# A change to a kernel

A Trainium2 kernel in raw Bass. Each change is traced through the code before it is run; then its result is given, and at the end why.

## The inputs

From the reference program:

~~~python
kernel_name = 'mk_prb_d2_jaxref_r8_6604c0'
~~~

The reference program's inputs, by name, type and shape:

~~~text
L0_attn_x: float32 [16, 512, 128]
L0_attn_W: float32 [128, 128]
L0_attn_k_norm_w: float32 [8]
L0_attn_o_norm_w: float32 [128]
L0_attn_o_norm_b: float32 [128]
L0_attn_eta_raw: float32 [16]
L0_attn_lam_logit: float32 [16]
L0_ffn_w1_w: float32 [512, 128]
L0_ffn_w1_s: float32 [512]
L0_ffn_w2_w: float32 [512, 128]
L0_ffn_w2_s: float32 [512]
L0_ffn_h1_w: float32 [512, 512]
L0_ffn_h1_s: float32 [512]
L0_ffn_h2_w: float32 [512, 512]
L0_ffn_h2_s: float32 [512]
L0_ffn_w3_w: float32 [128, 512]
L0_ffn_w3_s: float32 [128]
L1_attn_Wq: float32 [128, 128]
L1_attn_bq: float32 [128]
L1_attn_Wk: float32 [128, 128]
L1_attn_bk: float32 [128]
L1_attn_Wv: float32 [128, 128]
L1_attn_bv: float32 [128]
L1_attn_Wo: float32 [128, 128]
L1_attn_bo: float32 [128]
L1_attn_gamma: float32 [16]
L1_ffn_W: float32 [128, 128]
L1_ffn_b: float32 [128]
L1_ffn_V_r: float32 [128, 32]
L1_ffn_C: float32 [128, 32]
~~~

## The kernel

This version passes the check below. Parts that the changes do not touch are left out, as marked.

~~~python
import concourse.bass as bass
from concourse import mybir
from contextlib import ExitStack
F32 = mybir.dt.float32
F32R = mybir.dt.float32r
I32 = mybir.dt.int32
ALU = mybir.AluOpType
ACT = mybir.ActivationFunctionType
AX = mybir.AxisListType
B, L, D = 16, 512, 128
H, DH = 16, 8
HID = 512
P = 128
NT = L // P
NB = HID // P
RANK = 32
# ... lines 17 to 23 stand in the diff
W1, W2, H1, H2, W3 = 0, NB, 2 * NB, 2 * NB + NB * NB, 2 * NB + 2 * NB * NB
NW = W3 + NB
def build(nc, io, out):
    scr = {}
    for name in ("xnT", "P", "K", "R", "fac", "W", "ffnT"):
        rows = B + 1 if name in ("xnT", "ffnT") else B
        scr[name] = nc.dram_tensor("scratch_" + name, [rows, P, L], F32).ap()
    with ExitStack() as ctx:
        c = constants(nc, ctx)
        setup(nc, io, c)
# ... lines 34 to 38 left out
def constants(nc, ctx):
    c = Tiles()
    def sb(name, shape, dt=F32):
        return ctx.enter_context(nc.sbuf_tensor(name, shape, dt))
    c.ident = sb("ident", [P, P])
    c.head_ones = sb("head_ones", [P, P])
    c.tri = sb("tri", [P, P])
    c.w_hi = sb("w_hi", [P, NW, P], F32R)
    c.w_lo = sb("w_lo", [P, NW, P], F32R)
    c.ws_t = sb("ws_t", [P, P])
# ... lines 49 to 55 left out
    c.knw = sb("knw", [P, 1])
    c.gate = sb("gate", [P, 1])
    c.pfac = sb("pfac", [P, BLK])
    c.kfac = sb("kfac", [P, BLK])
# ... lines 60 to 65 left out
    c.eps_rms = sb("eps_rms", [P, 1])
    c.flag = sb("flag", [1, 1], I32)
    return c
def setup(nc, io, c):
    ctx = ExitStack()
    with ctx:
        def sb(name, shape, dt=F32):
            return ctx.enter_context(nc.sbuf_tensor(name, shape, dt))
        def sem(name):
            return ctx.enter_context(nc.semaphore(name))
# ... lines 76 to 81 left out
        par = sb("par", [P, 4])
# ... lines 83 to 86 left out
        peaks = sb("peaks", [P, NW // NB])
        peak = sb("peak", [P, 1])
        ftmp = sb("ftmp", [1, 2])
        ps = [ctx.enter_context(nc.psum_tensor(f"ps_set{i}", [P, 4, P], F32)) for i in range(2)]
        ps_s = ctx.enter_context(nc.psum_tensor("ps_small", [P, 4, P], F32))
        ps_d = ctx.enter_context(nc.psum_tensor("ps_dec", [P, 4, P], F32))
# ... lines 93 to 96 left out
        hi_done = sem("s_hi")
        lo_done = sem("s_lo")
# ... lines 99 to 111 left out
        NG = len(groups)
        loads = []
        def add(dst, src):
            loads.append((dst, src))
# ... lines 116 to 120 left out
        for n, name in enumerate(("L0_attn_W", "L1_attn_Wq", "L1_attn_Wk", "L1_attn_Wv", "L1_attn_Wo", "L1_ffn_W")):
            add(nats[:, n, :], io[name])
        add(natr[:, 0, :], io["L1_ffn_V_r"])
        add(natr[:, 1, :], io["L1_ffn_C"])
        for dst, name in ((c.s1, "L0_ffn_w1_s"), (c.s2, "L0_ffn_w2_s"), (c.t1, "L0_ffn_h1_s"), (c.t2, "L0_ffn_h2_s")):
            add(dst[:, :], io[name].rearrange("(o p) -> p o", p=P))
        add(c.s3[:, :], io["L0_ffn_w3_s"].rearrange("(p o) -> p o", o=1))
        for n, name in enumerate(("L1_attn_bq", "L1_attn_bk", "L1_attn_bv")):
            add(c.b_second[:, n * P:(n + 1) * P], io[name].partition_broadcast(P))
        add(c.b_second[:, 3 * P:4 * P], io["L1_attn_bo"].partition_broadcast(P))
# ... lines 131 to 143 stand in the diff
            def _(sp):
                for dst, src in loads[0::2]:
                    sp.dma_start(dst, src).then_inc(loaded, 16)
            @block.gpsimd
            def _(pool):
                pool.memset(c.ident[:, :], 0.0).then_inc(pool_chain, 1)
                pool.memset(c.head_ones[:, :], 1.0).then_inc(pool_chain, 1)
                pool.memset(c.tri[:, :], 1.0).then_inc(pool_chain, 1)
                pool.memset(c.eps_ln[:, :], LN_EPS)
                pool.memset(c.eps_rms[:, :], F32_EPS).then_inc(pool_chain, 1)
# ... lines 154 to 159 left out
                pool.affine_select(out=heads, in_=heads, compare_op=ALU.is_ge, fill=0.0,
                                   base=0, pattern=[[-DH, H], [0, DH]], channel_multiplier=1).then_inc(pool_chain, 1)
                pool.wait_ge(pool_chain, 5)
                pool.affine_select(out=heads, in_=heads, compare_op=ALU.is_ge, fill=0.0,
                                   base=DH - 1, pattern=[[DH, H], [0, DH]], channel_multiplier=-1).then_inc(const_done, 1)
            @block.tensor
            def _(pe):
                pe.wait_ge(const_done, 1)
                pe.wait_ge(loaded, NL)
                for g, blocks in enumerate(groups):
                    if g >= 2:
                        pe.wait_ge(lo_done, g - 1)
                    for n, b in enumerate(blocks):
                        last = nc.tensor.transpose(ps[g % 2][:, n, :], b, c.ident[:, :])
                    last.then_inc(tr_done, 1)
                for n in range(4):
                    last = nc.tensor.transpose(ps_s[:, n, :], nats[:, n, :], c.ident[:, :])
                last.then_inc(small_tr, 1)
# ... lines 178 to 180 left out
                nc.tensor.transpose(ps_s[0:RANK, 2, :], natr[:, 1, :], c.ident[:, :]).then_inc(small_tr, 1)
# ... lines 182 to 185 left out
                for n in range(NT):
                    last = nc.tensor.transpose(ps_d[:, n, :], dec_t[:, n * P:(n + 1) * P], c.ident[:, :])
# ... lines 188 to 192 left out
            def _(act):
# ... lines 194 to 199 left out
                for g in range(NG):
                    act.wait_ge(tr_done, g + 1)
                    act.activation(c.w_hi[:, NB * g:NB * g + NB, :], ps[g % 2][:, :, :], ACT.Copy).then_inc(hi_done, 1)
                act.wait_ge(small_tr, 1)
                act.activation(c.ws_t[:, :], ps_s[:, 0, :], ACT.Copy).then_inc(small_cp, 1)
                act.activation(c.w_second[:, 0:3 * P].rearrange("p (n k) -> p n k", n=3), ps_s[:, 1:4, :], ACT.Copy).then_inc(small_cp, 1)
                act.wait_ge(small_tr, 2)
                act.activation(c.wo_t[:, :], ps_s[:, 0, :], ACT.Copy).then_inc(small_cp, 1)
                act.activation(vr_t[:, :, :], ps_s[0:RANK, 1:3, :], ACT.Copy).then_inc(small_cp, 1)
# ... lines 209 to 213 left out
            def _(dve):
                chain = [0]
                def link(ins):
                    chain[0] += 1
                    ins.then_inc(vec, 1)
                    dve.wait_ge(vec, chain[0])
# ... lines 220 to 226 left out
                link(dve.tensor_scalar(work[:, 7:8], work[:, 3:4], -1.0, 1.0, ALU.mult, ALU.add))
                link(dve.tensor_tensor(work[:, 8:9], work[:, 7:8], work[:, 1:2], ALU.mult))
                link(dve.tensor_scalar(c.gate[:, :], work[:, 8:9], 1.0 / DH, None, ALU.mult))
                link(dve.memset(c.kfac[:, 3:4], 1.0))
                link(dve.tensor_scalar(c.pfac[:, 0:1], c.gate[:, :], work[:, 3:4], None, ALU.mult))
                for i in range(1, BLK):
                    link(dve.tensor_scalar(c.pfac[:, i:i + 1], c.pfac[:, i - 1:i], work[:, 3:4], None, ALU.mult))
                    link(dve.tensor_scalar(c.kfac[:, 3 - i:4 - i], c.kfac[:, 4 - i:5 - i], work[:, 3:4], None, ALU.mult))
                link(dve.tensor_tensor(work[:, 9:10], work[:, 4:5], work[:, 4:5], ALU.mult))
                link(dve.tensor_tensor(c.lam4[:, :], work[:, 9:10], work[:, 9:10], ALU.mult))
# ... lines 237 to 476 stand in the diff
    BPS = L // BLK // SLOTS
    BSEG = SEG // BLK
    SPS = BSEG // BPS
    NSEG = L // SEG
    with ctx:
        def sb(name, shape, dt=F32):
            return ctx.enter_context(nc.sbuf_tensor(name, shape, dt))
        def sem(name):
            return ctx.enter_context(nc.semaphore(name))
# ... lines 486 to 515 left out
        x_in = sem("f_x_in")
# ... lines 517 to 528 left out
        with nc.Block() as block:
            @block.sync
            def _(sp):
                def load(seg, u):
                    sp.wait_ge(seg_done, seg + 1)
                    for tile, name in ((seg_p, "P"), (seg_k, "K"), (seg_r, "R")):
                        for g in range(G):
                            sp.dma_start(tile[u][:, g, :, :], over_groups(name)[:, g, :, bass.ds(seg * SEG, SEG)]
                                         ).then_inc(seg_in[u], 16)
                def store(seg, u):
                    sp.wait_ge(seg_done, seg + 3)
                    for g in range(G):
                        sp.dma_start(over_groups("W")[:, g, :, bass.ds(seg * SEG, SEG)], seg_w[u][:, g, :, :]
                                     ).then_inc(w_out[u], 16)
# ... lines 543 to 553 left out
            def _(dve):
# ... lines 555 to 560 left out
                with dve.Fori(0, NSEG // 2) as it:
                    for u in range(2):
                        dve.wait_ge(seg_in[u], it * (48 * G) + 48 * G)
                        dve.wait_ge(w_out[u], it * (16 * G) + 16 * G)
                        for b in range(BSEG):
                            blk = it * (2 * BSEG) + (u * BSEG + b)
                            t = slice(b * BLK, b * BLK + BLK)
                            par = b % 2
# ... lines 569 to 733 left out
            def _(pe):
# ... lines 735 to 761 left out
                def first(slot, o):
# ... lines 763 to 771 left out
                pe.sem_inc(hl_ok, NB)
                pe.wait_ge(ready, 1)
                with pe.Fori(0, SLOTS) as slot:
                    gates(slot, 0)
                    gates(slot, 1)
                    second(slot, 0)
                    second(slot, 1)
                    gates(slot, 2)
                    gates(slot, 3)
                    second(slot, 2)
                    second(slot, 3)
                    for o in range(NB):
                        first(slot, o)
                    output(slot)
# ... lines 786 to 804 stand in the diff
    HEADS = H // 2
    with ctx:
        def sb(name, shape):
            return ctx.enter_context(nc.sbuf_tensor("l1_" + name, shape, F32))
        def pb(name):
            return ctx.enter_context(nc.psum_tensor("l1_" + name, [P, NT, P], F32))
        def sem(name):
            return ctx.enter_context(nc.semaphore("l1_" + name))
        def two(name, shape):
            return [sb(name + "0", shape), sb(name + "1", shape)]
        tile = [P, NT, P]
        x_in, f_in = two("x_in", tile), two("f_in", [P, L])
        w_in, fac_in = two("w_in", [P, L]), two("fac_in", [P, L])
        y_t = sb("y_t", [P, L])
        stats = sb("stats", [P, NT, 6])
# ... lines 820 to 823 left out
        yn, yw, xf, xn = sb("yn", tile), sb("yw", tile), sb("xf", tile), sb("xn", tile)
        x1 = two("x1", tile)
        x1b = two("x1b", tile)
        xnT = sb("xnT", tile)
# ... lines 828 to 836 left out
        ps_y, ps_x, ps_q, ps_o, ps_m, ps_kv = pb("ps_y"), pb("ps_x"), pb("ps_q"), pb("ps_o"), pb("ps_m"), pb("ps_kv")
        ps_s = ctx.enter_context(nc.psum_tensor("l1_ps_s", [P, 2, HW], F32))
        in_ok = [sem("in_ok0"), sem("in_ok1")]
        y_ok, y_tr, f_tr = sem("y_ok"), sem("y_tr"), sem("f_tr")
        stat, aggregating, st1, st2 = sem("stat"), sem("aggregating"), sem("st1"), sem("st2")
# ... lines 842 to 844 left out
        xn_ok, x_tr, xT_ok = sem("xn_ok"), sem("x_tr"), sem("xT_ok")
        qkv_mm, qkv_ok, qd_ok, q_tr, qT_ok = sem("qkv_mm"), sem("qkv_ok"), sem("qd_ok"), sem("q_tr"), sem("qT_ok")
        kv_ok, tri_mm, qs_ok, o_ok = sem("kv_ok"), sem("tri_mm"), sem("qs_ok"), sem("o_ok")
        past_mm, past_ok, o_mm, oT_ok = sem("past_mm"), sem("past_ok"), sem("o_mm"), sem("oT_ok")
        out_mm, res_ok, stored = sem("out_mm"), sem("res_ok"), sem("stored")
        def walk(engine, step):
            def outside(k):
                step(*[Sequence(None, k + d) if 0 <= k + d < B else None for d in (-1, 0, 1, 2)])
            for k in (-2, -1, 0):
                outside(k)
            with engine.Fori(0, B // 2 - 2) as turn:
                for k in (1, 2):
# ... lines 857 to 865 stand in the diff
                def load(l):
                    by_token = io["L0_attn_x"][l.row(), :, :].rearrange("b (t p) d -> p (b t) d", p=P)
                    sp.dma_start(w_in[l.slot][:, :], scr["W"][l.row(), :, :].rearrange("b p t -> p (b t)")).then_inc(in_ok[l.slot], 16)
                    sp.dma_start(fac_in[l.slot][:, :], scr["fac"][l.row(), :, :].rearrange("b p t -> p (b t)")).then_inc(in_ok[l.slot], 16)
                    sp.dma_start(f_in[l.slot][:, :], scr["ffnT"][l.row(1), :, :].rearrange("b p t -> p (b t)")).then_inc(in_ok[l.slot], 16)
                    sp.dma_start(x_in[l.slot][:, :, :], by_token).then_inc(in_ok[l.slot], 16)
                load(Sequence(None, 0))
                load(Sequence(None, 1))
                with sp.Fori(0, B // 2 - 1) as turn:
                    for off in range(2):
                        sp.wait_ge(xf_ok, Sequence(turn, off).count(1, 1))
                        load(Sequence(turn, off + 2))
            @block.gpsimd
            def _(pool):
                def outputs(l):
                    pool.wait_ge(in_ok[l.slot], l.loads())
                    pool.wait_ge(y_tr, l.count(1, 1))
                    pool.tensor_tensor(y_t[:, :], w_in[l.slot][:, :], fac_in[l.slot][:, :], ALU.mult).then_inc(y_ok, 1)
                def weighted(l):
                    pool.wait_ge(yn_ok, l.count(1, 2))
                    pool.tensor_tensor(yw[:, :, :], yn[:, :, :], c.ow[:, :].unsqueeze(1).to_broadcast(tile), ALU.mult).then_inc(yw_ok, 1)
                def residual(l):
                    pool.wait_ge(xf_ok, l.count(1, 1))
                    pool.wait_ge(xn_ok, l.count(1, 1))
                    pool.wait_ge(yw_ok, l.count(1, 2))
                    pool.tensor_tensor(x1[l.slot][:, :, :], yw[:, :, :], xf[:, :, :], ALU.add).then_inc(x1_ok, 1)
                def straight(n):
# ... lines 893 to 895 left out
                    pool.tensor_tensor(x1b[n.slot][:, :, :], x1[n.slot][:, :, :], qkv[n.slot][:, :, 3 * P:4 * P], ALU.add).then_inc(x1b_ok, 1)
                def decayed(m, t):
                    pool.wait_ge(qkv_ok, m.count(NT, t + 2))
                    pool.tensor_tensor(qd[m.slot][:, t, :], qkv[m.slot][:, t, 0:P], c.dec[:, t, :], ALU.mult).then_inc(qd_ok, 1)
# ... lines 900 to 906 left out
                def step(f, n, m, l):
                    at(l, outputs)
                    at(n, outer, 2)
                    at(n, outer, 3)
                    at(n, straight)
                    at(l, weighted)
                    at(m, outer, 0)
                    at(l, residual)
                    at(m, decayed, 0)
                    at(m, decayed, 1)
                    at(m, outer, 1)
                    at(m, decayed, 2)
                    at(m, decayed, 3)
# ... lines 920 to 923 left out
            def _(act):
# ... lines 925 to 927 left out
                def norm1(l):
                    act.wait_ge(nm1_ok, l.count(1, 1))
                    act.wait_ge(yw_ok, l.count(1, 1))
                    for t in range(NT):
                        ins = act.activation(yn[:, t, :], ps_y[:, t, :], ACT.Identity, scale=rs1[:, t:t + 1], bias=nm1[:, t:t + 1])
# ... lines 933 to 936 left out
                def norm2(m):
                    act.wait_ge(nm2_ok, m.count(1, 1))
                    act.wait_ge(x_tr, m.count(1, 1))
                    for t in range(NT):
                        ins = act.activation(xn[:, t, :], x1[m.slot][:, t, :], ACT.Identity, scale=rs2[:, t:t + 1], bias=nm2[:, t:t + 1])
                    ins.then_inc(xn_ok, 1)
                def normed(m):
                    act.wait_ge(x_tr, m.count(1, 2))
                    act.wait_ge(qkv_mm, m.count(NT, 1))
                    act.activation(xnT[:, :, :], ps_x[:, :, :], ACT.Copy).then_inc(xT_ok, 1)
# ... lines 947 to 953 left out
                def store(f):
                    act.wait_ge(res_ok, f.count(1, 3))
                    act.dma_start(out[f.row(), :, :].rearrange("b (t p) d -> p (b t) d", p=P), res[:, :, :]).then_inc(stored, 16)
                def step(f, n, m, l):
                    at(m, norm2)
                    at(m, normed)
                    at(l, root1)
                    at(f, attended)
                    at(l, norm1)
                    at(l, root2)
                    at(f, store)
                    at(n, queries)
# ... lines 966 to 974 left out
                def statistics(l, src, mv, done, links):
                    for t in range(NT):
                        ins = dve.bn_stats(out=stats[:, t, :], in_=src[:, t, :])
                    ins.then_inc(stat, 1)
                    dve.wait_ge(stat, l.count(2, links))
                    dve.sem_inc(aggregating, 1)
                    for t in range(NT):
                        ins = dve.bn_aggr(out=mv[:, t, :], in_=stats[:, t:t + 1, :])
                    ins.then_inc(done, 1)
# ... lines 984 to 1028 left out
                def step(f, n, m, l):
                    at(m, scale2)
                    at(n, scores, 0)
                    at(n, state, 0)
                    at(l, stats1)
                    at(n, scores, 1)
                    at(n, state, 1)
                    at(m, project, 0)
                    at(l, scale1)
                    at(n, scores, 2)
                    at(n, state, 2)
                    at(l, branches)
                    at(m, project, 1)
                    at(n, scores, 3)
                    at(m, project, 2)
                    at(f, result)
                    at(l, stats2)
                    at(m, project, 3)
# ... lines 1047 to 1065 left out
                def normed(m):
                    pe.wait_ge(xn_ok, m.count(1, 3))
                    pe.wait_ge(xf_ok, m.count(1, 1))
                    for t in range(NT):
                        ins = nc.tensor.transpose(ps_x[:, t, :], xn[:, t, :], c.ident[:, :])
                    ins.then_inc(x_tr, 1)
# ... lines 1072 to 1143 left out
    arrays, io = {}, {}
# ... lines 1145 to 1147 left out
        io[name] = nc.dram_tensor(f"in_{name}_dram", a.shape, _mybir.dt.from_np(a.dtype), kind="ExternalInput").ap()
# ... lines 1149 to 1152 left out
~~~

## The check

Each version is built for the chip and then run in the instruction-level simulator with its race detector on. The run must end, and the outputs must be finite and agree with the reference within bounds. A version can fail by a data race, a semaphore race, a deadlock, NaN or inf, wrong values, a read of memory that it has not written, or a refusal by the build. The simulator fills memory that was never written with NaN and refuses most reads of bytes that still belong to an earlier tile. The race detector takes semaphore waits and drains, with what follows from them, as order. Queue order serves between TensorE's matmuls and transposes, except in the row-tile case below; on another engine it does not order a compute instruction's write after an earlier compute instruction's read, whatever the distance. It also counts as data races, when nothing orders them, two engines on one PSUM bank and 32-partition quadrant, reads included; two matmuls from different row tiles of one tiling mode into one bank and quadrant; and two Pool instructions in which different Q7 cores both read or both write the same 16 partitions, the cores being counted from each operand's start partition. A wait on an engine's compute instruction covers its earlier compute instructions. Most reads of SBUF or PSUM bytes last written under another tensor's name are refused, padding included.

## Change 1, to the kernel above

~~~diff
--- before.py
+++ after.py
@@ -17,7 +17,6 @@
 G = B * H // P
 BG = B // G
 BLK = 4
-PAIRS = BLK * (BLK - 1) // 2
 SEG = 64
 LN_EPS = 1e-5
 F32_EPS = 1.1920928955078125e-07
@@ -131,13 +130,10 @@
         add(bf[:, :], io["L1_ffn_b"].partition_broadcast(P))
         add(c.ow[:, :], io["L0_attn_o_norm_w"].partition_broadcast(P))
         add(c.ob[:, :], io["L0_attn_o_norm_b"].rearrange("(p o) -> p o", o=1))
-        by_head = lambda name: io[name].rearrange("(h o) -> h o", o=1)
-        for d in range(DH):
-            for n, name in enumerate(("L0_attn_lam_logit", "L0_attn_eta_raw", "L1_attn_gamma")):
-                add(par[d:P:DH, n:n + 1], by_head(name))
-            add(par[d * H:(d + 1) * H, 3:4], by_head("L0_attn_lam_logit"))
-        for h in range(H):
-            add(c.knw[h * DH:(h + 1) * DH, 0:1], io["L0_attn_k_norm_w"].rearrange("(d o) -> d o", o=1))
+        for n, name in enumerate(("L0_attn_lam_logit", "L0_attn_eta_raw", "L1_attn_gamma")):
+            add(par[:, n:n + 1], io[name].unsqueeze(1).to_broadcast([H, DH]))
+        add(par[:, 3:4], io["L0_attn_lam_logit"].unsqueeze(0).to_broadcast([BG, H]))
+        add(c.knw[:, :], io["L0_attn_k_norm_w"].unsqueeze(0).to_broadcast([H, DH]))
         NL = 16 * len(loads)
         with nc.allow_non_contiguous_dma(reason='a few hundred words of scales and per-head factors'), nc.Block() as block:
             @block.sync
@@ -237,240 +233,348 @@
                 dve.tensor_tensor_scan(dec_t[:, 1:L], par[:, 2:3].to_broadcast([P, L - 1]), ones[:, 0:L - 1], 1.0,
                                        ALU.mult, ALU.mult).then_inc(dec_ready, 1)
                 link(dve.tensor_tensor(c.b_second[:, 3 * P:4 * P], c.b_second[:, 3 * P:4 * P], bf[:, :], ALU.add))
+                def largest(g):
+                    return dve.tensor_reduce(peaks[:, g:g + 1], c.w_lo[:, NB * g:NB * g + NB, :].bitcast(F32), AX.XY, ALU.max,
+                                             apply_absolute_value=True)
                 for g in range(NG):
                     dve.wait_ge(hi_done, g + 1)
                     lo = c.w_lo[:, NB * g:NB * g + NB, :]
                     ins = dve.tensor_tensor(lo, ps[g % 2][:, :, :], c.w_hi[:, NB * g:NB * g + NB, :].bitcast(F32), ALU.subtract)
                     ins.then_inc(lo_done, 1)
-                    dve.wait_ge(lo_done, g + 1)
-                    link(dve.tensor_reduce(peaks[:, g:g + 1], lo.bitcast(F32), AX.XY, ALU.max, apply_absolute_value=True))
+                    if g > 0:
+                        dve.wait_ge(lo_done, g)
+                        largest(g - 1)
+                dve.wait_ge(lo_done, NG)
+                link(largest(NG - 1))
                 dve.tensor_reduce(peak[:, :], peaks[:, :], AX.X, ALU.max).then_inc(peak_done, 1)
                 dve.wait_ge(peak_tr, 1)
                 link(dve.tensor_reduce(ftmp[:, 0:1], ps[0][0:1, 0, :], AX.X, ALU.max))
                 link(dve.tensor_scalar(ftmp[:, 1:2], ftmp[:, 0:1], 0.0, None, ALU.is_gt))
                 dve.tensor_copy(c.flag[:, :], ftmp[:, 1:2])
+class Sequence:
+    def __init__(self, turn, off):
+        self.turn, self.off, self.slot = turn, off, off % 2
+    def count(self, each, more):
+        if self.turn is None:
+            return self.off * each + more
+        return self.turn * (2 * each) + (self.off * each + more)
+    def loads(self):
+        if self.turn is None:
+            return 64 * (self.off // 2 + 1)
+        return self.turn * 64 + 64 * (self.off // 2 + 1)
+    def stores(self):
+        if self.turn is None:
+            return 16 * (self.off // 2 + 1)
+        return self.turn * 16 + 16 * (self.off // 2 + 1)
+    def row(self, more=0):
+        return bass.ds(self.count(1, more), 1)
+def at(s, stage, *more):
+    if s is not None:
+        stage(s, *more)
 def prepare(nc, io, scr, c):
     ctx = ExitStack()
+    NBLK = L // BLK
+    SWEEPS = 2 * (BLK - 1)
     with ctx:
         def sb(name, shape, dt=F32):
-            return ctx.enter_context(nc.sbuf_tensor(name, shape, dt))
+            return ctx.enter_context(nc.sbuf_tensor("p_" + name, shape, dt))
         def sem(name):
-            return ctx.enter_context(nc.semaphore(name))
-        x_in = sb("p_x", [P, 2, NT, P])
-        stats = sb("p_stats", [P, NT, 6])
-        mv = sb("p_mv", [P, NT, 2])
-        std = sb("p_std", [P, NT])
-        rstd = sb("p_rstd", [P, NT])
-        xn = sb("p_xn", [P, NT, P])
-        xnT = sb("p_xnT", [P, L])
-        sq = sb("p_sq", [P, L])
-        rms = sb("p_rms", [P, L])
-        rrms = sb("p_rrms", [P, L])
-        kT = sb("p_kT", [P, L])
-        k2 = sb("p_k2", [P, L])
-        fac = sb("p_fac", [P, L])
-        kout = sb("p_kout", [P, L])
-        prod = sb("p_prod", [P, PAIRS, L // BLK])
-        coup = sb("p_coup", [P, PAIRS, L // BLK])
-        rp = sb("p_rp", [P, 2, L])
-        tmp_r = sb("p_tmp_r", [P, 3, L // BLK])
-        tmp_p = sb("p_tmp_p", [P, 3, L // BLK])
-        ps_x = ctx.enter_context(nc.psum_tensor("p_ps_x", [P, L], F32))
-        ps_s = ctx.enter_context(nc.psum_tensor("p_ps_s", [P, L], F32))
-        ps_q = ctx.enter_context(nc.psum_tensor("p_ps_q", [P, L], F32))
-        ps_k = ctx.enter_context(nc.psum_tensor("p_ps_k", [P, L], F32))
-        ps_n = ctx.enter_context(nc.psum_tensor("p_ps_n", [P, 8, L // BLK], F32))
-        x_ready = [sem(f"p_x_ready{u}") for u in range(2)]
-        x_free = sem("p_x_free")
-        stat = sem("p_stat")
-        aggregating = sem("p_aggregating")
-        std_ok = sem("p_std")
-        xn_ok = sem("p_xn")
-        x_tr = sem("p_x_tr")
-        xT_ok = sem("p_xT")
-        sq_ok = sem("p_sq")
-        s_mm = sem("p_s_mm")
-        q_mm = sem("p_q_mm")
-        rms_ok = sem("p_rms")
-        rr_ok = sem("p_rr")
-        k_ok = sem("p_k")
-        k2_ok = sem("p_k2")
-        k_mm = sem("p_k_mm")
-        fac_ok = sem("p_fac")
-        prod_ok = sem("p_prod")
-        n_mm = sem("p_n_mm")
-        coup_ok = sem("p_coup")
-        coup_free = sem("p_coup_free")
-        r_in = sem("p_r_in")
-        p_in = sem("p_p_in")
-        kout_ok = sem("p_kout")
-        r_step = sem("p_r_step")
-        p_step = sem("p_p_step")
-        st_x = sem("p_st_x")
-        st_f = sem("p_st_f")
-        st_k = sem("p_st_k")
-        st_r = sem("p_st_r")
-        st_p = sem("p_st_p")
+            return ctx.enter_context(nc.semaphore("p_" + name))
+        def two(name, shape):
+            return [sb(name + "0", shape), sb(name + "1", shape)]
+        def two_sems(name):
+            return [sem(name + "0"), sem(name + "1")]
+        def pb(name):
+            return ctx.enter_context(nc.psum_tensor("p_" + name, [P, NT, P], F32))
+        tile = [P, NT, P]
+        x_in = two("x", tile)
+        stats = sb("stats", [P, NT, 6])
+        mv = sb("mv", [P, NT, 2])
+        std, rstd, nm = sb("std", [P, NT]), sb("rstd", [P, NT]), sb("nm", [P, NT])
+        xn = two("xn", tile)
+        sq = sb("sq", tile)
+        ssq, rms, rrms = sb("ssq", [P, NT * H]), sb("rms", [P, NT * H]), sb("rrms", [P, NT * H])
+        keys_t = sb("keys", tile)
+        xnT, kT = two("xnT", [P, L]), two("kT", [P, L])
+        k2 = sb("k2", [P, L])
+        fac, kout = two("fac", [P, L]), two("kout", [P, L])
+        prod = sb("prod", [P, BLK - 1, BLK - 1, NBLK])
+        coup = two("coup", [P, BLK - 1, BLK - 1, NBLK])
+        rr, pp = two("rr", [P, L]), two("pp", [P, L])
+        tmp_r, tmp_p = sb("tmp_r", [P, BLK - 1, NBLK]), sb("tmp_p", [P, BLK - 1, NBLK])
+        ps_x, ps_k, ps_s, ps_f = pb("ps_x"), pb("ps_k"), pb("ps_s"), pb("ps_f")
+        ps_n = [pb(f"ps_n{d}") for d in range(1, BLK)]
+        x_ready = two_sems("x_ready")
+        stat, aggregating, stat_ok, std_ok, rstd_ok, nm_ok = (sem("stat"), sem("aggregating"), sem("stat_ok"), sem("std_ok"),
+                                                              sem("rstd_ok"), sem("nm_ok"))
+        xn_ok, sq_ok, ssq_ok, rms_ok, rrms_ok, keys_ok = (sem("xn_ok"), sem("sq_ok"), sem("ssq_ok"), sem("rms_ok"),
+                                                          sem("rrms_ok"), sem("keys_ok"))
+        x_tr, k_tr, xT_ok, kT_ok = sem("x_tr"), sem("k_tr"), sem("xT_ok"), sem("kT_ok")
+        s_mm, r_in = sem("s_mm"), sem("r_in")
+        k2_ok, f_mm, fac_ok = sem("k2_ok"), sem("f_mm"), sem("fac_ok")
+        prod_ok, n_mm, coup_ok = sem("prod_ok"), sem("n_mm"), sem("coup_ok")
+        p_in, kout_ok = sem("p_in"), sem("kout_ok")
+        r_step, p_step = sem("r_step"), sem("p_step")
+        st_x, st_f, st_k, st_r, st_p = (two_sems("st_x"), two_sems("st_f"), two_sems("st_k"), two_sems("st_r"),
+                                        two_sems("st_p"))
         def by_pos(ap):
             return ap.rearrange("p (b i) -> p i b", i=BLK)
-        def later(i0, ap):
-            return by_pos(ap)[:, i0:BLK, :]
-        def bcast(ap, n):
-            return ap.to_broadcast([P, n, L // BLK])
-        first = [0, 3, 5]
-        def sweep(eng, ap, tmp, step, it):
-            at = 0
-            for j in range(BLK - 1):
-                n = BLK - 1 - j
-                if at:
-                    eng.wait_ge(step, it * 6 + at)
-                eng.tensor_tensor(tmp[:, 0:n, :], coup[:, first[j]:first[j] + n, :],
-                                  bcast(by_pos(ap)[:, j:j + 1, :], n), ALU.mult).then_inc(step, 1)
-                at += 1
-                eng.wait_ge(step, it * 6 + at)
-                last = eng.tensor_tensor(later(j + 1, ap), later(j + 1, ap), tmp[:, 0:n, :], ALU.add)
-                last.then_inc(step, 1)
-                at += 1
+        def sweep(eng, n, ap, tmp, step, j):
+            rest = BLK - 1 - j
+            if j > 0:
+                eng.wait_ge(step, n.count(SWEEPS, 2 * SWEEPS + 2 * j))
+            eng.tensor_tensor(tmp[:, 0:rest, :], coup[n.slot][:, 0:rest, j, :],
+                              by_pos(ap)[:, j:j + 1, :].to_broadcast([P, rest, NBLK]), ALU.mult).then_inc(step, 1)
+            eng.wait_ge(step, n.count(SWEEPS, 2 * SWEEPS + 2 * j + 1))
+            later = by_pos(ap)[:, j + 1:BLK, :]
+            eng.tensor_tensor(later, later, tmp[:, 0:rest, :], ALU.add).then_inc(step, 1)
+        def walk(engine, step):
+            def outside(k):
+                step(*[Sequence(None, k + d) if 0 <= k + d < B else None for d in range(3)])
+            for k in (-2, -1):
+                outside(k)
+            with engine.Fori(0, B // 2 - 1) as turn:
+                for k in (0, 1):
+                    step(*[Sequence(turn, k + d) for d in range(3)])
+            for k in (B - 2, B - 1):
+                outside(k)
         with nc.Block() as block:
             @block.sync
             def _(sp):
-                def load(n, u):
-                    sp.wait_ge(x_free, n + 1)
-                    sp.dma_start(x_in[:, u, :, :],
-                                 io["L0_attn_x"][bass.ds(n, 1), :, :].rearrange("b (t p) d -> p (b t) d", p=P)
-                                 ).then_inc(x_ready[u], 16)
-                def store(n, again=False):
+                def load(s):
+                    if s.turn is not None or s.off >= 2:
+                        sp.wait_ge(xn_ok, s.count(1, -1))
+                    sp.dma_start(x_in[s.slot][:, :, :], io["L0_attn_x"][s.row(), :, :].rearrange("b (t p) d -> p (b t) d", p=P)
+                                 ).then_inc(x_ready[s.slot], 16)
+                def store(n):
                     def put(name, tile, done):
-                        sp.dma_start(scr[name][bass.ds(n, 1), :, :].rearrange("b p t -> p (b t)"), tile).then_inc(done, 16)
-                    sp.wait_ge(xT_ok, n + 1)
-                    put("xnT", xnT[:, :], st_x)
-                    if again:
-                        sp.dma_start(scr["xnT"][B, :, :], xnT[:, :]).then_inc(st_x, 16)
-                    sp.wait_ge(kout_ok, n + 1)
-                    put("K", kout[:, :], st_k)
-                    sp.wait_ge(fac_ok, n + 1)
-                    put("fac", fac[:, :], st_f)
-                    sp.wait_ge(r_step, n * 6 + 6)
-                    put("R", rp[:, 1, :], st_r)
-                    sp.wait_ge(p_step, n * 6 + 6)
-                    put("P", rp[:, 0, :], st_p)
-                load(0, 0)
-                with sp.Fori(0, B // 2 - 1) as half:
+                        sp.dma_start(scr[name][n.row(), :, :].rearrange("b p t -> p (b t)"), tile[n.slot][:, :]).then_inc(done[n.slot], 16)
+                    sp.wait_ge(xT_ok, n.count(1, 2))
+                    put("xnT", xnT, st_x)
+                    sp.wait_ge(kout_ok, n.count(1, 3))
+                    put("K", kout, st_k)
+                    sp.wait_ge(fac_ok, n.count(1, 2))
+                    put("fac", fac, st_f)
+                    sp.wait_ge(r_step, n.count(SWEEPS, 3 * SWEEPS))
+                    put("R", rr, st_r)
+                    sp.wait_ge(p_step, n.count(SWEEPS, 3 * SWEEPS))
+                    put("P", pp, st_p)
+                for off in range(3):
+                    load(Sequence(None, off))
+                with sp.Fori(0, B // 2 - 2) as turn:
+                    for off in range(2):
+                        load(Sequence(turn, off + 3))
+                        store(Sequence(turn, off))
+                load(Sequence(None, B - 1))
+                for off in range(B - 4, B):
+                    store(Sequence(None, off))
+                sp.dma_start(scr["xnT"][B, :, :], xnT[(B - 1) % 2][:, :]).then_inc(st_x[(B - 1) % 2], 16)
+                for done in (st_x, st_k, st_f, st_r, st_p):
                     for u in range(2):
-                        load(half * 2 + (u + 1), 1 - u)
-                        store(half * 2 + u)
-                load(B - 1, 1)
-                store(B - 2)
-                store(B - 1, again=True)
-                for done in (st_x, st_k, st_f, st_r, st_p):
-                    sp.wait_ge(done, 16 * B + (32 if done is st_x else 16))
+                        more = 16 if done is st_x and u == (B - 1) % 2 else 0
+                        sp.wait_ge(done[u], 16 * (B // 2) + 16 + more)
             @block.gpsimd
             def _(pool):
-                pool.sem_inc(coup_free, 1)
-                pool.sem_inc(st_k, 16)
-                pool.sem_inc(st_p, 16)
-                with pool.Fori(0, B) as it:
-                    pool.wait_ge(k_ok, it + 1)
-                    pool.wait_ge(st_p, it * 16 + 16)
-                    pool.tensor_tensor(by_pos(rp[:, 0, :]), by_pos(kT[:, :]),
-                                       c.pfac[:, :].unsqueeze(2).to_broadcast([P, BLK, L // BLK]),
-                                       ALU.mult).then_inc(p_in, 1)
-                    pool.wait_ge(st_k, it * 16 + 16)
-                    pool.tensor_tensor(by_pos(kout[:, :]), by_pos(kT[:, :]),
-                                       c.kfac[:, :].unsqueeze(2).to_broadcast([P, BLK, L // BLK]),
-                                       ALU.mult).then_inc(kout_ok, 1)
-                    pool.wait_ge(coup_ok, it * 6 + 6)
-                    pool.wait_ge(p_in, it + 1)
-                    sweep(pool, rp[:, 0, :], tmp_p, p_step, it)
-                    pool.wait_ge(p_step, it * 6 + 6)
-                    pool.sem_inc(coup_free, 1)
+                def scaled(n):
+                    pool.wait_ge(kT_ok, n.count(1, 2))
+                    pool.wait_ge(st_p[n.slot], n.stores())
+                    pool.tensor_tensor(by_pos(pp[n.slot][:, :]), by_pos(kT[n.slot][:, :]),
+                                       c.pfac[:, :].unsqueeze(2).to_broadcast([P, BLK, NBLK]), ALU.mult).then_inc(p_in, 1)
+                def solve(n):
+                    pool.wait_ge(coup_ok, n.count(1, 2))
+                    pool.wait_ge(p_in, n.count(1, 3))
+                    for j in range(BLK - 1):
+                        sweep(pool, n, pp[n.slot][:, :], tmp_p, p_step, j)
+                def step(n, m, l):
+                    at(n, scaled)
+                    at(n, solve)
+                pool.sem_inc(p_in, 2)
+                pool.sem_inc(p_step, 2 * SWEEPS)
+                for u in range(2):
+                    pool.sem_inc(st_p[u], 16)
+                walk(pool, step)
             @block.scalar
             def _(act):
-                act.sem_inc(st_x, 16)
-                act.sem_inc(st_f, 16)
-                act.sem_inc(st_r, 16)
-                with act.Fori(0, B) as it:
-                    act.wait_ge(stat, it * 2 + 2)
+                def root(l):
+                    act.wait_ge(stat_ok, l.count(1, 1))
                     act.activation(std[:, :], mv[:, :, 1], ACT.Sqrt, bias=c.eps_ln[:, :]).then_inc(std_ok, 1)
-                    act.wait_ge(x_tr, it + 1)
-                    act.wait_ge(st_x, it * 16 + 16)
-                    act.activation(xnT[:, :], ps_x[:, :], ACT.Copy).then_inc(xT_ok, 1)
-                    act.activation(sq[:, :], ps_x[:, :], ACT.Square).then_inc(sq_ok, 1)
-                    act.wait_ge(q_mm, it + 1)
-                    act.activation(rms[:, :], ps_q[:, :], ACT.Sqrt, bias=c.eps_rms[:, :], scale=1.0 / DH).then_inc(rms_ok, 1)
-                    act.wait_ge(s_mm, it + 1)
-                    act.wait_ge(st_r, it * 16 + 16)
-                    act.activation(rp[:, 1, :], ps_s[:, :], ACT.Copy).then_inc(r_in, 1)
-                    act.wait_ge(k_ok, it + 1)
-                    act.activation(k2[:, :], kT[:, :], ACT.Square).then_inc(k2_ok, 1)
-                    act.wait_ge(n_mm, it + 1)
-                    act.wait_ge(coup_free, it + 1)
-                    at = 0
-                    for j in range(BLK - 1):
-                        for i in range(j + 1, BLK):
-                            act.activation(coup[:, at, :], ps_n[:, at, :], ACT.Copy,
-                                           scale=c.pfac[:, i - j - 1:i - j]).then_inc(coup_ok, 1)
-                            at += 1
-                    act.wait_ge(k_mm, it + 1)
-                    act.wait_ge(st_f, it * 16 + 16)
-                    act.activation(fac[:, :], ps_k[:, :], ACT.Identity, scale=c.gate[:, :], bias=1.0).then_inc(fac_ok, 1)
+                def norm(l):
+                    act.wait_ge(nm_ok, l.count(1, 1))
+                    act.wait_ge(x_tr, l.count(1, 1))
+                    for t in range(NT):
+                        ins = act.activation(xn[l.slot][:, t, :], x_in[l.slot][:, t, :], ACT.Identity,
+                                             scale=rstd[:, t:t + 1], bias=nm[:, t:t + 1])
+                    ins.then_inc(xn_ok, 1)
+                def square(l):
+                    act.wait_ge(ssq_ok, l.count(1, 1))
+                    act.wait_ge(xn_ok, l.count(1, 1))
+                    act.activation(sq[:, :, :], xn[l.slot][:, :, :], ACT.Square).then_inc(sq_ok, 1)
+                def root_mean(m):
+                    act.wait_ge(ssq_ok, m.count(1, 2))
+                    act.activation(rms[:, :], ssq[:, :], ACT.Sqrt, bias=c.eps_rms[:, :], scale=1.0 / DH).then_inc(rms_ok, 1)
+                def normed(m):
+                    act.wait_ge(st_x[m.slot], m.stores())
+                    act.wait_ge(x_tr, m.count(1, 3))
+                    act.activation(xnT[m.slot][:, :], ps_x[:, :, :].rearrange("p a b -> p (a b)"), ACT.Copy).then_inc(xT_ok, 1)
+                def keys(m):
+                    act.wait_ge(prod_ok, m.count(1, 1))
+                    act.wait_ge(kout_ok, m.count(1, 1))
+                    act.wait_ge(p_in, m.count(1, 1))
+                    act.wait_ge(k_tr, m.count(1, 2))
+                    act.activation(kT[m.slot][:, :], ps_k[:, :, :].rearrange("p a b -> p (a b)"), ACT.Copy, scale=c.knw[:, :]).then_inc(kT_ok, 1)
+                def static(m):
+                    act.wait_ge(st_r[m.slot], m.stores())
+                    act.wait_ge(s_mm, m.count(1, 1))
+                    act.activation(rr[m.slot][:, :], ps_s[:, :, :].rearrange("p a b -> p (a b)"), ACT.Copy).then_inc(r_in, 1)
+                def key_squares(n):
+                    act.wait_ge(kT_ok, n.count(1, 2))
+                    act.activation(k2[:, :], kT[n.slot][:, :], ACT.Square).then_inc(k2_ok, 1)
+                def couplings(n):
+                    act.wait_ge(r_step, n.count(SWEEPS, SWEEPS))
+                    act.wait_ge(p_step, n.count(SWEEPS, SWEEPS))
+                    act.wait_ge(n_mm, n.count(1, 2))
+                    for d in range(1, BLK):
+                        ins = act.activation(coup[n.slot][:, d - 1, 0:BLK - d, :], ps_n[d - 1][:, 0:BLK - d, :], ACT.Copy,
+                                             scale=c.pfac[:, d - 1:d])
+                    ins.then_inc(coup_ok, 1)
+                def factors(n):
+                    act.wait_ge(st_f[n.slot], n.stores())
+                    act.wait_ge(f_mm, n.count(1, 1))
+                    act.activation(fac[n.slot][:, :], ps_f[:, :, :].rearrange("p a b -> p (a b)"), ACT.Identity,
+                                   scale=c.gate[:, :], bias=1.0).then_inc(fac_ok, 1)
+                def step(n, m, l):
+                    at(n, key_squares)
+                    at(m, normed)
+                    at(m, root_mean)
+                    at(l, root)
+                    at(n, couplings)
+                    at(n, factors)
+                    at(l, norm)
+                    at(m, keys)
+                    at(l, square)
+                    at(m, static)
+                act.sem_inc(xT_ok, 1)
+                act.sem_inc(kT_ok, 1)
+                act.sem_inc(r_in, 1)
+                act.sem_inc(coup_ok, 1)
+                act.sem_inc(fac_ok, 1)
+                for u in range(2):
+                    act.sem_inc(st_x[u], 16)
+                    act.sem_inc(st_f[u], 16)
+                    act.sem_inc(st_r[u], 16)
+                walk(act, step)
             @block.vector
             def _(dve):
-                dve.sem_inc(x_free, 2)
-                with dve.Fori(0, B // 2) as half:
-                    for u in range(2):
-                        it = half * 2 + u
-                        dve.wait_ge(x_ready[u], half * 16 + 16)
-                        for t in range(NT):
-                            last = dve.bn_stats(stats[:, t, :], x_in[:, u, t, :])
-                        last.then_inc(stat, 1)
-                        dve.wait_ge(stat, it * 2 + 1)
-                        dve.sem_inc(aggregating, 1)
-                        for t in range(NT):
-                            last = dve.bn_aggr(mv[:, t, :], stats[:, t, :])
-                        last.then_inc(stat, 1)
-                        dve.wait_ge(std_ok, it + 1)
-                        dve.reciprocal(rstd[:, :], std[:, :]).then_inc(rr_ok, 1)
-                        dve.wait_ge(rr_ok, it * 2 + 1)
-                        for t in range(NT):
-                            last = dve.tensor_scalar(xn[:, t, :], x_in[:, u, t, :], mv[:, t, 0:1], rstd[:, t:t + 1],
-                                                     ALU.subtract, ALU.mult)
-                        last.then_inc(xn_ok, 1)
-                        dve.wait_ge(xn_ok, it + 1)
-                        dve.sem_inc(x_free, 1)
-                        dve.wait_ge(rms_ok, it + 1)
-                        dve.reciprocal(rrms[:, :], rms[:, :]).then_inc(rr_ok, 1)
-                        dve.wait_ge(rr_ok, it * 2 + 2)
-                        dve.wait_ge(xT_ok, it + 1)
-                        dve.scalar_tensor_tensor(out=kT[:, :], in0=xnT[:, :], scalar=c.knw[:, :], in1=rrms[:, :],
-                                                 op0=ALU.mult, op1=ALU.mult).then_inc(k_ok, 1)
-                        dve.wait_ge(k_ok, it + 1)
-                        for j in range(BLK - 1):
-                            n = BLK - 1 - j
-                            last = dve.tensor_tensor(prod[:, first[j]:first[j] + n, :], later(j + 1, kT[:, :]),
-                                                     bcast(by_pos(kT[:, :])[:, j:j + 1, :], n), ALU.mult)
-                        last.then_inc(prod_ok, 1)
-                        dve.wait_ge(coup_ok, it * 6 + 6)
-                        dve.wait_ge(r_in, it + 1)
-                        sweep(dve, rp[:, 1, :], tmp_r, r_step, it)
-                        dve.wait_ge(kout_ok, it + 1)
-                        dve.wait_ge(k2_ok, it + 1)
+                def statistics(l):
+                    dve.wait_ge(x_ready[l.slot], l.stores())
+                    for t in range(NT):
+                        ins = dve.bn_stats(stats[:, t, :], x_in[l.slot][:, t, :])
+                    ins.then_inc(stat, 1)
+                def aggregate(l):
+                    dve.wait_ge(stat, l.count(1, 1))
+                    dve.sem_inc(aggregating, 1)
+                    for t in range(NT):
+                        ins = dve.bn_aggr(mv[:, t, :], stats[:, t, :])
+                    ins.then_inc(stat_ok, 1)
+                def scale(l):
+                    dve.wait_ge(std_ok, l.count(1, 1))
+                    dve.reciprocal(rstd[:, :], std[:, :]).then_inc(rstd_ok, 1)
+                def offset(l):
+                    dve.wait_ge(rstd_ok, l.count(1, 1))
+                    dve.scalar_tensor_tensor(out=nm[:, :], in0=mv[:, :, 0], scalar=-1.0, in1=rstd[:, :],
+                                             op0=ALU.mult, op1=ALU.mult).then_inc(nm_ok, 1)
+                def square_sums(m):
+                    dve.wait_ge(sq_ok, m.count(1, 1))
+                    dve.wait_ge(rms_ok, m.count(1, 1))
+                    dve.tensor_reduce(out=ssq[:, :], in_=sq[:, :, :].rearrange("p t (h k) -> p (t h) k", h=H),
+                                      axis=AX.X, op=ALU.add).then_inc(ssq_ok, 1)
+                def inverse_rms(m):
+                    dve.wait_ge(rms_ok, m.count(1, 2))
+                    dve.reciprocal(rrms[:, :], rms[:, :]).then_inc(rrms_ok, 1)
+                def keys(m):
+                    dve.wait_ge(k_tr, m.count(1, 1))
+                    dve.wait_ge(rrms_ok, m.count(1, 1))
+                    dve.tensor_tensor(keys_t[:, :, :].rearrange("p t (h k) -> p (t h) k", h=H),
+                                      xn[m.slot][:, :, :].rearrange("p t (h k) -> p (t h) k", h=H),
+                                      rrms[:, :].unsqueeze(2).to_broadcast([P, NT * H, DH]), ALU.mult).then_inc(keys_ok, 1)
+                def products(n):
+                    dve.wait_ge(n_mm, n.count(1, 1))
+                    dve.wait_ge(kT_ok, n.count(1, 2))
+                    k = by_pos(kT[n.slot][:, :])
+                    for d in range(1, BLK):
+                        ins = dve.tensor_tensor(prod[:, d - 1, 0:BLK - d, :], k[:, d:BLK, :], k[:, 0:BLK - d, :], ALU.mult)
+                    ins.then_inc(prod_ok, 1)
+                def outgoing(n):
+                    dve.wait_ge(st_k[n.slot], n.stores())
+                    dve.tensor_tensor(by_pos(kout[n.slot][:, :]), by_pos(kT[n.slot][:, :]),
+                                      c.kfac[:, :].unsqueeze(2).to_broadcast([P, BLK, NBLK]), ALU.mult).then_inc(kout_ok, 1)
+                def solve(n, j):
+                    if j == 0:
+                        dve.wait_ge(coup_ok, n.count(1, 2))
+                        dve.wait_ge(r_in, n.count(1, 2))
+                    sweep(dve, n, rr[n.slot][:, :], tmp_r, r_step, j)
+                def step(n, m, l):
+                    at(n, products)
+                    at(m, square_sums)
+                    at(l, statistics)
+                    at(n, outgoing)
+                    at(l, aggregate)
+                    at(m, inverse_rms)
+                    at(l, scale)
+                    at(l, offset)
+                    at(m, keys)
+                    at(n, solve, 0)
+                    at(n, solve, 1)
+                    at(n, solve, 2)
+                dve.sem_inc(rms_ok, 1)
+                dve.sem_inc(ssq_ok, 1)
+                dve.sem_inc(prod_ok, 2)
+                dve.sem_inc(kout_ok, 2)
+                for u in range(2):
+                    dve.sem_inc(st_k[u], 16)
+                dve.sem_inc(r_step, 2 * SWEEPS)
+                walk(dve, step)
             @block.tensor
             def _(pe):
-                with pe.Fori(0, B) as it:
-                    pe.wait_ge(xn_ok, it + 1)
-                    for t in range(NT):
-                        last = nc.tensor.transpose(ps_x[:, t * P:(t + 1) * P], xn[:, t, :], c.ident[:, :])
-                    last.then_inc(x_tr, 1)
-                    pe.wait_ge(sq_ok, it + 1)
-                    nc.tensor.matmul(ps_q[:, :], c.head_ones[:, :], sq[:, :], start=True, stop=True).then_inc(q_mm, 1)
-                    pe.wait_ge(xT_ok, it + 1)
-                    nc.tensor.matmul(ps_s[:, :], c.ws_t[:, :], xnT[:, :], start=True, stop=True).then_inc(s_mm, 1)
-                    pe.wait_ge(prod_ok, it + 1)
-                    nc.tensor.matmul(ps_n[:, 0:4, :], c.head_ones[:, :], prod[:, 0:4, :], start=True, stop=True)
-                    nc.tensor.matmul(ps_n[:, 4:6, :], c.head_ones[:, :], prod[:, 4:6, :], start=True, stop=True).then_inc(n_mm, 1)
-                    pe.wait_ge(k2_ok, it + 1)
-                    nc.tensor.matmul(ps_k[:, :], c.head_ones[:, :], k2[:, :], start=True, stop=True).then_inc(k_mm, 1)
+                def normed(m):
+                    pe.wait_ge(xn_ok, m.count(1, 1))
+                    pe.wait_ge(xT_ok, m.count(1, 1))
+                    for t in range(NT):
+                        ins = nc.tensor.transpose(ps_x[:, t, :], xn[m.slot][:, t, :], c.ident[:, :])
+                    ins.then_inc(x_tr, 1)
+                def keys(m):
+                    pe.wait_ge(keys_ok, m.count(1, 1))
+                    pe.wait_ge(kT_ok, m.count(1, 1))
+                    for t in range(NT):
+                        ins = nc.tensor.transpose(ps_k[:, t, :], keys_t[:, t, :], c.ident[:, :])
+                    ins.then_inc(k_tr, 1)
+                def static(m):
+                    pe.wait_ge(xT_ok, m.count(1, 2))
+                    pe.wait_ge(r_in, m.count(1, 1))
+                    nc.tensor.matmul(ps_s[:, :, :].rearrange("p a b -> p (a b)"), c.ws_t[:, :], xnT[m.slot][:, :],
+                                     start=True, stop=True).then_inc(s_mm, 1)
+                def couplings(n):
+                    pe.wait_ge(prod_ok, n.count(1, 3))
+                    pe.wait_ge(coup_ok, n.count(1, 1))
+                    for d in range(1, BLK):
+                        ins = nc.tensor.matmul(ps_n[d - 1][:, 0:BLK - d, :], c.head_ones[:, :], prod[:, d - 1, 0:BLK - d, :],
+                                               start=True, stop=True)
+                    ins.then_inc(n_mm, 1)
+                def factors(n):
+                    pe.wait_ge(k2_ok, n.count(1, 1))
+                    pe.wait_ge(fac_ok, n.count(1, 1))
+                    nc.tensor.matmul(ps_f[:, :, :].rearrange("p a b -> p (a b)"), c.head_ones[:, :], k2[:, :],
+                                     start=True, stop=True).then_inc(f_mm, 1)
+                def step(n, m, l):
+                    at(m, normed)
+                    at(n, couplings)
+                    at(n, factors)
+                    at(m, keys)
+                    at(m, static)
+                pe.sem_inc(x_tr, 2)
+                pe.sem_inc(k_tr, 1)
+                pe.sem_inc(n_mm, 1)
+                walk(pe, step)
 def recur_and_feed_forward(nc, io, scr, c):
     ctx = ExitStack()
     SLOTS = B
@@ -786,19 +890,6 @@
                 for o in range(NB):
                     second(SLOTS, o)
                 output(SLOTS)
-class Sequence:
-    def __init__(self, turn, off):
-        self.turn, self.off, self.slot = turn, off, off % 2
-    def count(self, each, more):
-        if self.turn is None:
-            return self.off * each + more
-        return self.turn * (2 * each) + (self.off * each + more)
-    def loads(self):
-        if self.turn is None:
-            return 64 * (self.off // 2 + 1)
-        return self.turn * 64 + 64 * (self.off // 2 + 1)
-    def row(self, more=0):
-        return bass.ds(self.count(1, more), 1)
 def second_layer(nc, io, scr, c, out):
     ctx = ExitStack()
     HW = DH * DH * H // 2
@@ -857,9 +948,6 @@
                     step(*[Sequence(turn, k + d) for d in (-1, 0, 1, 2)])
             for k in range(B - 3, B + 1):
                 outside(k)
-        def at(s, stage, *more):
-            if s is not None:
-                stage(s, *more)
         with nc.Block() as block:
             @block.sync
             def _(sp):
~~~

### Trace

1. The diff, in order.
 - `PAIRS` is removed.
 - Setup loads of `par` and `c.knw` become broadcast DMAs.
 - The setup peak reduction is delayed by one group (`peaks`, `lo_done`, `vec`).
 - `Sequence` moves up above `prepare`, `at` moves to module level, and `stores` is added.
 - `prepare` becomes a three-sequence pipeline `step(n, m, l)` with slotted tiles, seven PSUM tensors and new semaphores. The old copies of `Sequence` and `at` go.

2. Setup loads. G = 16·16/128 = 2 and BG = 8.
 - `par[:, n:n + 1]` has 128 elements. The source `[H, DH]` = [16, 8] gives element 8h+d the value h, as the old `par[d:P:DH]` did.
 - Column 3 takes [8, 16], so partition 16d+h gets h, matching the old slice. `c.knw` at 8h+d gets d.
 - Does a [128, 1] destination accept a [16, 8] source? Counts match, the destination steps partitions only in dim 0, and the Trainium skill says a DMA source may repeat. Whether the builder insists on equal shapes is not shown. `NL` follows `len(loads)`.

3. Peaks, NG = 44/4 = 11. At g=1, `dve.wait_ge(lo_done, 1)` precedes `largest(0)`, so subtract 0 has landed. At g=10, `largest(9)` has `lo_done` 10. The last has 11 and is linked. That `vec` wait covers the unlinked reductions before the final reduce.

4. Walk. k=-2 gives l=0; k=-1 gives m=0, l=1. Seven turns give n=0..13; k=14 gives n=14, m=15; k=15 gives n=15. Every stage sees 0..15.

5. Input ring. `load(s)` waits `xn_ok` ≥ s-1, which is norm(s-2); s=2 needs 1. Loads are 0–2, then 3–14 in six turns, then 15. Stores are 0–11, then 12–15. The statistics read of the old slot is behind `nm_ok`, which norm awaited. x_ready thresholds are 16(s//2+1), with only one load per slot in flight.

6. Statistics on VectorE. Can aggregate(l) overwrite `mv` while offset(l-1) reads it? `square_sums(l-1)` comes earlier in that step and waits `sq_ok` ≥ l. ScalarE's square(l-1) follows norm(l-1), which waited `nm_ok` ≥ l, so the read is done. `stats` is covered through `stat_ok` and `std_ok`. `scale(l)` overwrites `rstd` after `std_ok` ≥ l+1; root(l) follows norm(l-1) on ScalarE.

7. `xn` slots. norm(l) waits `x_tr` ≥ l+1. With two initial increments that is PE normed(l-2). VectorE keys(l-2) precedes offset(l), awaited through `nm_ok`. square(l-2) was awaited by square_sums(l-2), also before offset(l). All three readers are closed.

8. Key norm. square(l) needs `ssq_ok` ≥ l+1, which is square_sums(l-1) given one initial increment. square_sums(m) needs `rms_ok` ≥ m+1, which is root_mean(m-1). Can two engines' increments of `rms_ok` meet one wait? VectorE adds 1 before its first wait, and ScalarE adds only after `ssq_ok` ≥ 2, so the order is fixed. `rrms` is rewritten after products(m-1) waited `kT_ok` ≥ m+1, which leads through `k_tr` to `keys_ok` of m-1. `keys_t` is rewritten only after `k_tr` ≥ m+1, transpose m-1.

9. `kT`. ScalarE keys(m) waits `prod_ok`, `kout_ok` and `p_in` ≥ m+1; each starts at 2, so the uses of m-2 are finished. Its own read, key_squares(m-2), has no direct wait. In step m-1 `factors` waited `f_mm` ≥ m, whose matmul waited `k2_ok` ≥ m; that covers it, and also frees `k2`.

10. Couplings. products pairs k[j+d] with k[j]; `coup[d-1, j]` is scaled by `pfac[d-1]`. Sweep j reads `coup[:, 0:rest, j]` for i=j+d with d=1..3-j. That is the old algebra and only written entries. Matmuls are 384, 256 and 128 columns, in separate banks. `prod` waits `n_mm` ≥ n+1 (matmul n-1), and `ps_n` waits `coup_ok` ≥ n+1 (copy n-1). `coup[slot]` waits `r_step`, `p_step` ≥ 6n+6; starting at 12, that is solve n-2.

11. Sweeps. n=0: mult makes 13, wait 13, add makes 14, j=1 waits 14, end 18. The store waits 18. n=15 ends at 108 = 90+18. Sweep j=0 has no step wait, so can it overwrite `tmp_p` still read by the last add of n-1? Pool waits `p_in` ≥ n+3, from scaled(n), a later Pool instruction, so the add is covered. For `tmp_r`, `coup_ok` ≥ n+2 depends on `n_mm` ≥ n+2, hence `prod_ok` ≥ n+3 from products(n), which follows solve(n-1). It holds at n=15 too.

12. Outputs and PSUM. `stores()` is 16(s//2+1) with 16 added initially, so slot reuse waits for store s-2. Final counts are 144 per slot, and 160 for `st_x[1]` with the extra row. `ps_x`, `ps_k`, `ps_s` and `ps_f` each have one ScalarE reader, awaited by TensorE through `xT_ok`, `kT_ok`, `r_in` and `fac_ok`. Seven banks of eight are used.

13. Deadlock, step n. VectorE products and square_sums need only the previous step's outputs. ScalarE root_mean then runs, aggregate leads to root, scale and offset, and norm follows. TensorE normed, couplings and factors precede keys, which needs VectorE keys, and nothing there waits on solve(n). SP has load(n+2) after store(n-2), and that store needs only stages of n-2, factors(n-2) and solve(n-2) included. No cycle.

14. Legality and values. ScalarE reads PSUM and Pool touches SBUF only. `tensor_reduce` runs over 8 free elements into 64 columns, the per-head sum. `nm` = -mean·rstd gives the old normalisation. The tiles total some 50 KiB beside 45 KiB of weights.

15. Weighing. The riskiest new access is the unguarded-looking `tmp_p`/`tmp_r` rewrite at j=0, closed by `p_in` ≥ n+3 and `coup_ok` ≥ n+2. What remains is the broadcast DMA shape, which no printed line refuses. The forecast is a pass.

Verdict before the run: it passes the check (chance of passing: 80 in 100).

### Result

The version passed the check.

## Why change 1 passed

A near version failed with a data race:

~~~text
RaceCondition: Single-core race (core 0)
READ(w_lo) without proper synchronization with prior op WRITE(w_lo) which is DVE instruction #22, but this READ is only synchronized with DVE instructions through #21.
Prior Instruction I-255 : DVE TensorTensor wait:S[s_hi]>=1 out=[dt.float32r@w_lo_set:[[5632, 128], [1, 512]]] in=[dt.float32@ps_set0_set:[[512, 128], [1, 512]], dt.float32@w_hi_set:[[5632, 128], [1, 512]]] op=AluOpType.subtract  update:S[s_lo]++1
Current Instruction I-258 : DVE TensorReduce out=[dt.float32@peaks_set:[[11, 128], [1, 1]]] in=[dt.float32@w_lo_set:[[5632, 128], [128, 4], [1, 128]]] op=AluOpType.max axis=AxisListType.XY apply_absolute_value=True 
~~~

From that version to this one:

~~~diff
--- before.py
+++ after.py
@@ -243,4 +243,5 @@
                     ins.then_inc(lo_done, 1)
                     if g > 0:
+                        dve.wait_ge(lo_done, g)
                         largest(g - 1)
                 dve.wait_ge(lo_done, NG)
~~~

The most delicate place with a run behind it is the delayed peak reduction. `largest(g - 1)` reads the `c.w_lo` group that the subtract of trip g-1 wrote on the same engine. The subtract of trip g stands between them, but queue order alone does not make that write visible to the checker.

The passing line is `dve.wait_ge(lo_done, g)`. `lo_done` rises once per subtract, so at g=1 the value 1 proves subtract 0 finished, and at g=10 the value 10 covers group 9. `dve.wait_ge(lo_done, NG)` covers the last group.

The near version lacks exactly that line. Its message pairs the subtract I-255, which waits `S[s_hi]>=1` and so is g=0, with the reduction I-258, which writes the first `peaks` column. The read was synchronised only through DVE instruction #21, while the write is #22.

The deciding rule comes from the message. The Trainium skill on VectorE also says DRAIN does not make a same-engine read-after-write safe, but it measured that one intervening Vector operation removed the staleness. Harm on a chip from the near version is therefore unclear and was not run there.

The old code waited `lo_done` at g+1 before each reduction. In `prepare`, the printed waits also close the slot and scratch reuse.

The trace in hindsight. The forecast was right. Step 3 decided the place that the near run tests: it gave `lo_done` 1 before `largest(0)`, 10 before `largest(9)` and 11 for the last. Its NG of 11 rests on left-out lines for `groups`, though `peaks` has NW // NB = 11 columns.

Step 14 is false in "some 50 KiB beside 45 KiB of weights": the `prepare` tiles come to about 55 KiB per partition, and `w_hi` plus `w_lo` to 44 KiB. Nothing turns on it.

Step 2 left open whether a [128, 1] destination accepts a [16, 8] source; the pass settles that for the build and the simulator. Step 15 called the `tmp_p`/`tmp_r` rewrite riskiest; its two closing waits recount correctly, but no run removed them.

To carry over. When a same-engine consumer is delayed by one loop trip, check that a semaphore wait or an explicit drain still covers the producer of the trip it now reads; an intervening compute instruction on that queue does not satisfy the race detector.
